# A change to a kernel

A Trainium2 kernel in raw Bass. Each change is traced through the code before it is run; then its result is given, and at the end why.

## The inputs

From the reference program:

~~~python
kernel_name = 'mk_early_fusion_d2_tok_img256_r4_3bea68'
~~~

The reference program's inputs, by name, type and shape:

~~~text
x: float32 [8, 3, 128, 128]
txt: float32 [8, 128, 64]
L0_tok_Wp: float32 [768, 64]
L0_tok_bp: float32 [64]
L0_tok_W1: float32 [2, 64]
L0_tok_b1: float32 [64]
L0_tok_W2: float32 [64, 64]
L0_tok_b2: float32 [64]
L0_attn_W_alpha: float32 [64, 64]
L0_attn_W_beta: float32 [64, 64]
L0_attn_W_unary: float32 [64, 64]
L0_attn_b_unary: float32 [64]
L0_attn_W_r: float32 [64, 64]
L0_ffn_ln1_w: float32 [64]
L0_ffn_ln2_w: float32 [64]
L0_ffn_wq: float32 [64, 64]
L0_ffn_wk: float32 [32, 64]
L0_ffn_wv: float32 [32, 64]
L0_ffn_wo: float32 [64, 64]
L0_ffn_router_w: float32 [8, 64]
L0_ffn_w1: float32 [8, 170, 64]
L0_ffn_w2: float32 [8, 64, 170]
L0_ffn_w3: float32 [8, 170, 64]
L1_attn_Wt: float32 [64, 32]
L1_attn_Wx: float32 [32, 64]
L1_attn_bh: float32 [32]
L1_attn_Wa: float32 [32, 1]
L1_attn_ba: float32 [1]
L1_ffn_Wr: float32 [64, 8]
L1_ffn_br: float32 [8]
L1_ffn_W1: float32 [8, 64, 128]
L1_ffn_b1: float32 [8, 128]
L1_ffn_W2: float32 [8, 128, 64]
L1_ffn_b2: float32 [8, 64]
L1_ffn_gamma: float32 [64]
L1_ffn_beta: float32 [64]
~~~

## The kernel

This version passes the check below. Parts that the changes do not touch are left out, as marked.

~~~python
from contextlib import ExitStack
import numpy as np
import concourse.bass as bass
from concourse import mybir
ALU = mybir.AluOpType
ACT = mybir.ActivationFunctionType
F32 = mybir.dt.float32
BF16 = mybir.dt.bfloat16
X = mybir.AxisListType.X
B = 8
CH, HW, PS = 3, 128, 16
NPS = HW // PS
NPATCH = NPS * NPS
TXT = 128
N = NPATCH + TXT
D = 64
P = N // 2
NT = 2 * B
TOK = B * N
KC = CH * PS * PS // 128
PAIRS = B // 2
CW = 2 * N
NH, NKV, HD = 4, 2, 16
NE, HID = 8, 170
HALL = NE * HID
MT = -(-HALL // 128)
MPAD = MT * 128
U = 32
IB = 128 // U
NCH = P // IB
RND = 8
FE = 128
CAP = float(-(-TOK * 5 // (4 * 8)))
NEG = -1e30
EARLY = 7
POOLED = 6
# ... lines 37 to 43 stand in the diff
    ROOT[_name] = _at
    _at += _n
W64 = {}
_at = 0
for _name, _n in (("Wa", D), ("Wb", D), ("Wu", D + 1), ("WrT", D), ("ln1", 1),
                  ("q", 128), ("k", 128), ("ks", 128), ("v", NKV * HD),
                  ("rw", NE), ("w13", HALL), ("e1", NE // 2 * FE), ("ln2", 1),
                  ("wt", U), ("wx", 3 * U), ("wr", NE)):
    W64[_name] = (_at, _n)
    _at += _n
NW64 = _at
C128 = {}
_at = 0
for _name, _n in (("qtab", N), ("cos", N), ("sin", N), ("neg", P), ("rank", NE), ("wo", D),
                  ("w2", MT * D), ("was", RND * U), ("ba", 1), ("bh", 1), ("b1", NE), ("gamma", D), ("beta", D),
# ... lines 59 to 63 left out
def early_fusion(nc, patches, wpatch, txt, w64_d, tok66, tok3, eye_d, c128_d, idb_d, sel_d, rep_d, mask_d, hot_d, out):
    qrows = nc.dram_tensor("qrows", (2, B, 3, P, U), BF16, kind="Internal").ap()
    with ExitStack() as ctx:
        def sb(name, shape, dt=F32):
            return ctx.enter_context(nc.sbuf_tensor(name, shape, dt))
        S = {n: ctx.enter_context(nc.semaphore(n)) for n in (
            "ld_x0", "ld_x1", "ld_txt", "ld_eye", "ld_w64", "ld_c", "ld_tok", "ld_b", "ld_hot", "ld_rep", "st_q", "ld_q0", "ld_q1", "ld_q2", "ld_q3", "st_out",
            "filled", "gc_ready", "gt_ready", "lnw_ready",
            "dve", "var", "rstd", "fo",
            "hid_mm", "hid", "emb_mm", "emb", "embT", "h0",
            "gmm",
# ... lines 75 to 81 stand in the diff
            "z4", "fT_mm", "fT", "msum", "rl_mm", "rl_max", "rl_exp", "ld_mm", "r2max", "r2exp", "p_less", "e2exp",
            "wd", "z5", "hb", "dg", "wB_mm", "wbc", "w2s", "w2p", "b2", "e1_mm", "gelu", "e2_mm", "oT",
            "o_mm", "y_mean", "y_unit", "y_out", "y_last")}
        w64 = sb("w64", [128, NW64])
        c128 = sb("c128", [128, NC128])
        eyes = sb("eyes", [128, NEYE])
        xP = sb("xP", [128, KC, B * NPATCH])
        wpT = sb("wpT", [128, KC, D])
        t66 = sb("t66", [D + 2, D])
# ... lines 91 to 97 stand in the diff
            at, n = W64[name]
            return w64[:, at + lo:at + (n if hi is None else hi)]
        def c(name):
            at, n = C128[name]
            return c128[:, at:at + n]
        ident = eyes[:, 0:128]
        H = sb("H", [P, NT, D])
        Z = sb("Z", [P, NT, D])
        Y = sb("Y", [P, NT, D])
        XH = sb("XH", [P, 2, NT, D])
        XN, HZ = XH[:, 0], XH[:, 1]
        XR = XH[:, :, :, :].rearrange("p a t d -> p (a t d)").rearrange("p (t a d) -> p t a d", a=2, d=D)
        V = XN
        stat = sb("stat", [P, NT, 6])
        mv = sb("mv", [P, NT, 2])
        rstd = sb("rstd", [P, NT])
        mhalf = sb("mhalf", [P, NT])
        r2 = sb("r2", [P, NT])
        dg = sb("dg", [P, NT])
        TA = sb("TA", [128, TOK])
        TB = sb("TB", [128, TOK])
        embS = sb("embS", [128, B * NPATCH])
        ZV = sb("ZV", [D, B * D])
        PB = sb("PB", [128, B, D])
        Vall = sb("Vall", [P, NT, NKV, 2 * HD])
        mT = sb("mT", [128, B, N])
        mx = sb("mx", [P, B, 2, 128])
        SP_ = sb("SP_", [128, 2, 2, NH, 3 * P])
        mask = sb("mask", [P, P], BF16)
        PT = SP_[0:P, 0]
        yT = sb("yT", [128, 2, N])
        yrec = sb("yrec", [128, 2, N])
        ones = sb("ones", [128, 128])
# ... lines 131 to 138 stand in the diff
        ym = sb("ym", [128, N])
        QA = up_sb[:, :, :, :].rearrange("p a b n -> p (a b n)")[:, 0:TOK]
        kcs = SP_[:, :, :, :, :].rearrange("p a b c d -> p (a b c d)")[:, 0:4 * CW].rearrange("p (i j n) -> p i j n", i=2, j=2)
        qp = sb("qp", [P, 2, B, 3, U], BF16)
        qr = sb("qr", [P, NT, U])
        kb = xP[0:3 * U, 0:3, :].rearrange("p k n -> p (k n)")
        khi = xP[0:3 * U, 3:5, :].rearrange("p k n -> p (k n)").bitcast(BF16)[:, 0:TOK]
        RH = sb("RH", [3 * U + 6, B, 2, N], BF16)
        LQ_ = sb("LQ_", [128, B, NCH, 128], BF16)
        LQ = LQ_[0:3 * U + 6]
        TH = SP_[:, :, :, :, :].rearrange("p a b c d -> p (a b c d)")[:, 0:12 * CW].rearrange("p (s j n) -> p s j n", s=4, j=3)
# ... lines 150 to 155 left out
        dgw = Vall[0:B].rearrange("p t k e -> p (t k e)")[:, 0:B * NE]
# ... lines 157 to 164 left out
        ps = ctx.enter_context(nc.psum_tensor("ps", [128, 8, 512], F32))
        def bank(i, rows, *dims):
# ... lines 167 to 169 left out
            v = ps[0:rows, i, 0:n]
# ... lines 171 to 175 left out
        chosen = bank(7, P, 4, NT * NE).rearrange("p k (t e) -> p k t e", t=NT)
        pr, oh = chosen[:, 0], chosen[:, 1:4]
        total = bank(2, P, NT)
        def mm(out_, lhsT, rhs, start=True, stop=True, **k):
            return nc.tensor.matmul(out_, lhsT, rhs, start=start, stop=stop, **k)
        def bc(ap, n):
            return ap.unsqueeze(2).to_broadcast([ap.shape[0], ap.shape[1], n])
        def after(eng, name, n):
            if not isinstance(n, int) or n > 0:
                eng.wait_ge(S[name], n)
        block = ctx.enter_context(nc.Block())
        @block.sync
        def _(sp):
# ... lines 189 to 191 left out
            sp.dma_start(H[NPATCH:P, 0:NT:2, :], txt[:, 0:P - NPATCH, :].rearrange("b p d -> p b d")
                         ).then_inc(S["ld_txt"], 16)
            sp.dma_start(H[:, 1:NT:2, :], txt[:, P - NPATCH:TXT, :].rearrange("b p d -> p b d")
# ... lines 195 to 199 left out
            for c0 in range(PAIRS):
                images = slice(2 * c0, 2 * c0 + 2)
# ... lines 202 to 216 left out
                for i in range(2):
                    sp.dma_start(out[2 * g:2 * g + 2, i * P:(i + 1) * P, :].rearrange("b p d -> p b d"),
                                 Y[:, 4 * g + i:4 * g + 4:2, :]).then_inc(S["st_out"], 16)
            sp.wait_ge(S["st_out"], 32 * PAIRS)
        @block.gpsimd
        def _(pool):
            pool.dma_start(idb[:, :], idb_d).then_inc(S["ld_b"], 16)
            pool.dma_start(sel[:, :], sel_d).then_inc(S["ld_b"], 16)
            pool.dma_start(mask[:, :], mask_d).then_inc(S["ld_b"], 16)
            pool.dma_start(RH[3 * U:3 * U + 6, :, :, :], hot_d).then_inc(S["ld_hot"], 16)
# ... lines 227 to 233 stand in the diff
                nc.gpsimd.memset(ap, value).then_inc(S["filled"], 1)
            pool.wait_ge(S["filled"], FILLS)
            def inv_root(name, g, of, tiles=4):
                pool.wait_ge(S["var"], ROOT[name] + g + 1)
                part = of[:, tiles * g:tiles * g + tiles]
                nc.gpsimd.tensor_tensor(part, part, mhalf[:, 0:tiles], ALU.pow).then_inc(S["rstd"], 1)
            for g in range(PAIRS):
                inv_root("z1", g, rstd)
            pool.wait_ge(S["z1"], PAIRS)
            nc.gpsimd.tensor_tensor(HZ[:, :, :], H[:, :, :], Z[:, :, :], ALU.add).then_inc(S["hz1"], 1)
# ... lines 244 to 246 left out
            inv_root("z2", 0, rstd, NT)
            for g in range(PAIRS):
                pool.wait_ge(S["rope_cs"], g + 1)
                nc.gpsimd.tensor_tensor(TB[:, g * CW:(g + 1) * CW], kcs[:, g % 2, 0, :], kcs[:, g % 2, 1, :], ALU.add
# ... lines 251 to 257 left out
            for b in range(B):
                causal(b)
                if b == 5:
                    inv_root("xr", 0, r2)
            for g in range(1, PAIRS):
                inv_root("xr", g, r2)
            for m in range(POOLED):
                pool.wait_ge(S["u3"], m + 1)
                nc.gpsimd.tensor_tensor(BW0[:, m, :], silu[:, m % 2, :], bw[:, m % 2, :], ALU.mult).then_inc(S["bw"], 1)
# ... lines 267 to 270 left out
            nc.gpsimd.tensor_tensor(H[:, :, :], H[:, :, :], c("beta")[0:P].unsqueeze(1).to_broadcast([P, NT, D]),
# ... lines 272 to 277 left out
            def last_sum(g):
                t = slice(4 * g, 4 * g + 4)
# ... lines 280 to 289 left out
        def _(act):
# ... lines 291 to 301 left out
            act.wait_ge(S["filled"], 5)
# ... lines 303 to 305 left out
            def feature_major(dst, done, ready):
                for g in range(PAIRS):
                    act.wait_ge(done, g + 1)
                    nc.scalar.copy(dst[0:D, g * CW:(g + 1) * CW], bank(g, D, CW)).then_inc(ready, 1)
            def rows_in(q):
                act.wait_ge(S["zT_mm"], q + 1)
                nc.scalar.copy(TA[0:D, q * CW:(q + 1) * CW], bank(q, D, CW)).then_inc(S["zT"], 1)
# ... lines 313 to 333 left out
            for g in range(PAIRS):
                act.wait_ge(S["xT_mm"], g + 1)
                nc.scalar.copy(TB[0:D, g * CW:(g + 1) * CW], bank(XB[g], D, CW)).then_inc(S["xT"], 1)
            act.wait_ge(S["v_mm"], 1)
            nc.scalar.copy(Vall[:, :, :, 0:HD].rearrange("p t k e -> p (t k) e"), bank(4, P, NT * NKV, HD)).then_inc(S["vall"], 1)
            for g in range(PAIRS):
                act.wait_ge(S["mT_mm"], g + 1)
                nc.scalar.copy(mT[:, 2 * g:2 * g + 2, :].rearrange("p b n -> p (b n)"), bank(4 + g, 128, CW)).then_inc(S["mT"], 1)
# ... lines 342 to 346 left out
            for b in range(B):
                act.wait_ge(S["st_mm"], b + 1)
                after(act, "y_mm", b - 1)
                nc.scalar.activation(PT[:, b % 2, :, :], ps[0:P, 0:NH, 0:3 * P], ACT.Exp, scale=HD ** -0.5
# ... lines 351 to 354 left out
            for g in range(PAIRS):
                act.wait_ge(S["rT_mm"], g + 1)
                nc.scalar.copy(TA[:, g * CW:(g + 1) * CW], bank(g, 128, CW)).then_inc(S["rT"], 1)
            act.wait_ge(S["lg_max"], 1)
            nc.scalar.activation(pr, lg[:, :, :], ACT.Exp).then_inc(S["lg_exp"], 1)
            def silu_of(g, m):
                rows = min(128, HALL - 128 * m)
                after(act, "bw", g * MT + max(m - 1, 0))
                nc.scalar.activation(silu[0:rows, m % 2, :], ps[0:rows, 3 * (m % 2), 0:CW],
                                     ACT.Silu).then_inc(S["silu"], 1)
            for m in range(MT):
# ... lines 366 to 372 stand in the diff
                    act.wait_ge(S["silu"], m + 1)
# ... lines 374 to 380 stand in the diff
                    if m == 1 and g > 1:
                        attention_rows(g - 2)
                    if m == 3 and g > 1:
                        biased_keys(g - 2)
            def out_ready(g):
                act.wait_ge(S["dn_mm"], g * MT + MT)
                nc.scalar.copy(ym[:, :], bank(6, 128, N)).then_inc(S["ym"], 1)
            def attention_rows(c0):
                act.wait_ge(S["aT_mm"], c0 + 1)
                nc.scalar.copy(TB[0:D, c0 * CW:(c0 + 1) * CW], bank(7, D, CW)).then_inc(S["aT"], 1)
            def biased_keys(c0):
                act.wait_ge(S["k_mm"], c0 + 1)
                nc.scalar.activation(kb[:, c0 * CW:(c0 + 1) * CW], bank(7, 3 * U, CW), ACT.Identity,
# ... lines 394 to 400 left out
            def tanhs(b):
                for r in range(RND):
                    act.wait_ge(S["bld_mm"], b * RND + (r + 1))
                    after(act, "al_mm", b * RND // 2 + r // 2 - 1)
                    nc.scalar.activation(TH[:, r % 4, :, :], ps[:, 3 * (r % 2):3 * (r % 2) + 3, 0:CW],
# ... lines 406 to 414 left out
            def last_features(g):
                act.wait_ge(S["fT_mm"], g + 1)
                nc.scalar.copy(TA[:, g * CW:(g + 1) * CW], bank(FT[g], 128, CW)).then_inc(S["fT"], 1)
# ... lines 418 to 421 left out
            def gelus(c0, experts):
                for e in experts:
                    n = c0 * NE + e
                    act.wait_ge(S["e1_mm"], n // 2 + 1)
                    nc.scalar.activation(G1[:, 2 * c0:2 * c0 + 2, e, :], ps[:, 2 * (n % 3):2 * (n % 3) + 2, 0:CW], ACT.Gelu,
# ... lines 427 to 435 left out
            def token_rows(g):
# ... lines 437 to 439 left out
                after(act, "o_mm", g - 1)
# ... lines 441 to 448 left out
        def _(dve):
            count = [0]
            def link(ins, base=0):
                count[0] += 1
                ins.then_inc(S["dve"], 1)
                dve.wait_ge(S["dve"], base + count[0])
# ... lines 455 to 469 left out
            def variance(g):
                t = slice(4 * g, 4 * g + 4)
                V_.tensor_scalar(rstd[:, t], mv[:, t, 1], 1e-5, None, ALU.add).then_inc(S["var"], 1)
            def standard(src, dst, factor, g):
                for t in range(4 * g, 4 * g + 4):
                    last = V_.tensor_scalar(dst[:, t, :], src[:, t, :], mv[:, t, 0:1], factor[:, t:t + 1],
                                            ALU.subtract, ALU.mult)
                return last
            def norm(src, dst, name, chunks=range(PAIRS)):
                ready = None
                for g in chunks:
                    n_stats = stats(src, g)
                    if ready is not None:
                        dve.wait_ge(S["rstd"], ROOT[name] + ready + 1)
                        standard(src, dst, rstd, ready).then_inc(S[name], 1)
# ... lines 485 to 489 left out
                standard(src, dst, rstd, ready).then_inc(S[name], 1)
            dve.wait_ge(S["embT"], 1)
            V_.tensor_copy(H[0:NPATCH, 0:NT:2, :], bank(5, NPATCH, B, D)).then_inc(S["h0"], 1)
            dve.wait_ge(S["h0"], 1)
            dve.wait_ge(S["ld_txt"], 32)
            def centred(g):
                t = slice(4 * g, 4 * g + 4)
                return marked(V_.tensor_tensor(Z[:, t, :], H[:, t, :], bc(mv[:, t, 0], D), ALU.subtract))
            def scaled(dst, factor, g):
                t = slice(4 * g, 4 * g + 4)
                return V_.tensor_tensor(dst[:, t, :], Z[:, t, :], bc(factor[:, t], D), ALU.mult)
# ... lines 501 to 516 left out
            def diagonal(half):
                t = slice(8 * half, 8 * half + 8)
                return marked(V_.tensor_reduce(dg[:, t], Y[:, t, :], axis=X, op=ALU.add))
            def own_values(half):
                t = slice(8 * half, 8 * half + 8)
# ... lines 522 to 532 left out
            def attended(q):
                t = slice(8 * q, 8 * q + 8)
                dve.wait_ge(S["lo_mm"], q + 1)
                link(V_.tensor_tensor(Y[:, t, :], bank(2 + q, P, 8, D), Y[:, t, :], ALU.subtract))
# ... lines 537 to 543 left out
            def second_stats(g):
                t = slice(4 * g, 4 * g + 4)
# ... lines 546 to 567 left out
            for g in range(PAIRS):
                dve.wait_ge(S["qk_mm"], g + 1)
                after(dve, "keys", g - 1)
                for j, (dst, tab) in enumerate(((QA[:, g * CW:(g + 1) * CW], "qtab"), (kcs[:, g % 2, 0, :], "cos"),
                                                (kcs[:, g % 2, 1, :], "sin"))):
                    last = V_.tensor_tensor(dst.rearrange("p (i n) -> p i n", i=2),
                                            ps[:, QK[g % 2] + j, 0:CW].rearrange("p (i n) -> p i n", i=2),
                                            c(tab).unsqueeze(1).to_broadcast([128, 2, N]), ALU.mult)
# ... lines 576 to 579 left out
            for b in range(B):
                dve.wait_ge(S["s_mm"], b + 1)
                bk = 4 - 4 * (b % 2)
                V_.tensor_reduce(head_columns(b, 0), ps[0:P, bk:bk + NH, 0:P], axis=X, op=ALU.max)
                V_.tensor_reduce(head_columns(b, 1), ps[0:P, bk:bk + NH, P:3 * P], axis=X, op=ALU.max).then_inc(S["nmax"], 1)
# ... lines 585 to 587 left out
            def mean_square(g):
                t = slice(4 * g, 4 * g + 4)
# ... lines 590 to 596 left out
            def router_input(g):
                t = slice(4 * g, 4 * g + 4)
                dve.wait_ge(S["rstd"], ROOT["xr"] + g + 1)
                for half in range(2):
                    last = V_.tensor_tensor(XR[:, t, half, :], Y[:, t, :], bc(r2[:, t], D), ALU.mult)
                last.then_inc(S["xr"], 1)
            def normalise(b):
                bk = 4 + b % 4
                dve.wait_ge(S["y_mm"], b + 1)
                V_.reciprocal(yrec[:, b % 2, :], ps[:, bk, N:2 * N]).then_inc(S["y_rec"], 1)
                dve.wait_ge(S["y_rec"], b + 1)
                after(dve, "pr_mm", b - 1)
                V_.tensor_tensor(yT[:, b % 2, :], ps[:, bk, 0:N], yrec[:, b % 2, :], ALU.mult).then_inc(S["y_sb"], 1)
            def residual(b):
                dve.wait_ge(S["z2"], 1)
                dve.wait_ge(S["pr_mm"], b + 1)
                V_.tensor_tensor(Y[:, 2 * b:2 * b + 2, :], ps[0:P, 4 + b % 4, 2 * N:2 * N + 2 * D].rearrange("p (t d) -> p t d", t=2),
# ... lines 614 to 630 left out
            dve.wait_ge(S["lg_mm"], 1)
            link(V_.tensor_reduce(sm[:, 0, :], bank(4, P, NT, NE), axis=X, op=ALU.max))
            V_.tensor_tensor(lg[:, :, :], bank(4, P, NT, NE), bc(sm[:, 0, :], NE), ALU.subtract).then_inc(S["lg_max"], 1)
            dve.wait_ge(S["lg_exp"], 1)
            link(V_.tensor_reduce(sm[:, 1, :], pr, axis=X, op=ALU.add))
            link(V_.reciprocal(sm[:, 1, :], sm[:, 1, :]))
            link(V_.tensor_tensor(pr, pr, bc(sm[:, 1, :], NE), ALU.mult))
            def unweighted(m):
                rows = min(128, HALL - 128 * m)
                dve.wait_ge(S["silu"], m + 1)
                V_.tensor_tensor(BW0[0:rows, m, :], silu[0:rows, m % 2, :], ps[0:rows, 3 * (m % 2) + 1, 0:CW],
                                 ALU.mult).then_inc(S["bw"], 1)
            rank = c("rank")[0:P].unsqueeze(1).to_broadcast([P, NT, NE])
            def first_max(src, work, dst, s):
# ... lines 645 to 648 left out
                link(V_.tensor_tensor(dst, work, bc(s, NE), ALU.is_equal))
            first_max(pr, oh[:, 0], picked[:, :, :], sm[:, 2, :])
            link(V_.scalar_tensor_tensor(oh[:, 1], picked[:, :, :], -2.0, pr, ALU.mult, ALU.add))
            first_max(oh[:, 1], oh[:, 2], oh[:, 2], sm[:, 3, :])
            link(V_.tensor_tensor(picked[:, :, :], picked[:, :, :], oh[:, 2], ALU.add))
            link(V_.tensor_tensor(pr, pr, picked[:, :, :], ALU.mult))
            link(V_.tensor_reduce(total, pr, axis=X, op=ALU.add))
            link(V_.tensor_scalar(sm[:, 0, :], total, 1e-9, None, ALU.add))
            link(V_.reciprocal(sm[:, 0, :], sm[:, 0, :]))
            link(V_.tensor_tensor(pr, pr, bc(sm[:, 0, :], NE), ALU.mult))
            def split3(src, hi, mid, lo, rest):
                link(V_.tensor_copy(hi, src))
# ... lines 661 to 667 stand in the diff
            def add_mixture(g):
                dve.wait_ge(S["ymT_mm"], g + 1)
                V_.tensor_tensor(H[:, bass.ds(g * 4, 4), :].rearrange("p (i h) d -> p i h d", i=2),
                                 H[:, bass.ds(g * 4, 4), :].rearrange("p (i h) d -> p i h d", i=2),
                                 bank(7, P, 2, 2, D).rearrange("p h i d -> p i h d"), ALU.add).then_inc(S["h2"], 1)
            def weighted_0(m):
                rows = min(128, HALL - 128 * m)
                dve.wait_ge(S["up_mm"], m + 1)
                after(dve, "dn_mm", max(m - 1, 0))
                V_.tensor_tensor(hh[0:rows, m % 2, :], BW0[0:rows, m, :], ps[0:rows, 3 * (m % 2) + 2, 0:CW],
                                 ALU.mult).then_inc(S["hh"], 1)
            def attention_queries(c0):
                images = slice(2 * c0, 2 * c0 + 2)
                dve.wait_ge(S["q_mm"], c0 + 1)
                qv = qp[:, :, images, :, :].rearrange("p h b a u -> p b h a u")
                split3(bank(7, P, 2, 2, U), qv[:, :, :, 0, :], qv[:, :, :, 1, :], qv[:, :, :, 2, :],
                       qr[:, 4 * c0:4 * c0 + 4, :].rearrange("p (b h) u -> p b h u", h=2)).then_inc(S["qp"], 1)
            def key_part(c0, part):
                cols = slice(c0 * CW, (c0 + 1) * CW)
                images = slice(2 * c0, 2 * c0 + 2)
# ... lines 688 to 690 left out
                if part == 0:
                    dve.wait_ge(S["kb"], c0 + 1)
                    marked(V_.tensor_copy(khi[:, cols], kb[:, cols]))
                if part == 1:
                    for s in range(2):
                        V_.tensor_copy(RH[0:U, images, s, :], pair(khi[0:U]))
                if part == 2:
                    marked(V_.tensor_tensor(kb[:, cols], kb[:, cols], khi[:, cols], ALU.subtract))
                if part == 3:
                    marked(V_.tensor_copy(khi[:, cols], kb[:, cols]))
                if part == 4:
                    for s in range(2):
                        V_.tensor_copy(RH[U:2 * U, images, s, :], pair(khi[U:2 * U]))
                if part == 5:
                    V_.tensor_tensor(RH[2 * U:3 * U, images, 0, :], pair(kb[2 * U:3 * U]), pair(khi[2 * U:3 * U]), ALU.subtract)
                if part == 6:
                    V_.tensor_tensor(RH[2 * U:3 * U, images, 1, :], pair(kb[2 * U:3 * U]), pair(khi[2 * U:3 * U]), ALU.subtract
                                     ).then_inc(S["kp"], 1)
            def keys(c0):
                for part in range(7):
                    key_part(c0, part)
            def gated(g):
                for m in range(MT):
                    rows = min(128, HALL - 128 * m)
                    bk = 3 * (m % 2)
                    dve.wait_ge(S["silu"], g * MT + (m + 1))
# ... lines 717 to 722 stand in the diff
                    if m == 5 and g > 1:
                        attention_queries(g - 2)
                    if g == PAIRS - 1:
                        key_part(0, m)
                    if m == 7:
                        add_mixture(g - 1)
                    if m == 8:
                        dve.wait_ge(S["h2"], g)
                        n_stats = stats(H, g - 1)
                    if m == 9:
# ... lines 733 to 740 left out
            dve.wait_ge(S["bw"], MT)
            for m in range(MT):
# ... lines 743 to 750 left out
            def shift_rows(b):
# ... lines 752 to 754 left out
                for k in range(2):
                    last = V_.tensor_scalar(AL[:, k, :], bank(6, 128, 2, N)[:, k, :], c("ba"), ast[:, k, 1:2],
                                            ALU.add, ALU.subtract)
# ... lines 758 to 763 left out
            def key_rows(b):
                dve.wait_ge(S["pt2_mm"], b + 1)
                rows = bank(7, P, 2, 256)
                V_.tensor_copy(PT2[:, :, 0:128], rows[:, :, 0:128])
                for odd in range(2):
                    last = V_.tensor_copy(
                        PT2[:, :, 128:N].rearrange("p t (k o q) -> p t k o q", o=2, q=IB)[:, :, :, odd, :],
                        rows[:, :, 128 + 64 * odd:N + 64 * odd].rearrange("p t (k o q) -> p t k o q", o=2, q=IB)[:, :, :, odd, :])
# ... lines 772 to 776 left out
            def feature_sums(g):
                dve.wait_ge(S["fT"], g + 1)
                return V_.tensor_reduce(ms[0:D, 2 * g:2 * g + 2],
                                        TA[0:D, g * CW:(g + 1) * CW].rearrange("p (b n) -> p b n", b=2), axis=X, op=ALU.add)
# ... lines 781 to 785 left out
            def ffn_input(g):
                dve.wait_ge(S["rstd"], ROOT["z4"] + g + 1)
                for t in range(4 * g, 4 * g + 4):
                    last = V_.tensor_scalar(XR[:, t, :, :], H[:, t, :].unsqueeze(1).to_broadcast([P, 2, D]), mv[:, t, 0:1],
                                            rstd[:, t:t + 1], ALU.subtract, ALU.mult)
# ... lines 791 to 819 left out
            V_.tensor_scalar(rt[:, 0, :], bank(7, B, NE), rs[:, 0:1], None, ALU.subtract).then_inc(S["rl_max"], 1)
# ... lines 821 to 829 left out
            V_.tensor_scalar(rt[:, 3, :], rt[:, 2, :], rs[:, 2:3], None, ALU.subtract).then_inc(S["r2max"], 1)
# ... lines 831 to 833 left out
            def first_max8(src, dst, s):
                link(V_.tensor_reduce(s, src, axis=X, op=ALU.max))
                link(V_.tensor_scalar(dst, src, s, None, ALU.is_equal))
                link(V_.tensor_tensor(dst, dst, c("rank")[0:B], ALU.mult))
                link(V_.tensor_reduce(rs[:, 4:5], dst, axis=X, op=ALU.max))
                link(V_.tensor_scalar(dst, dst, rs[:, 4:5], None, ALU.is_equal))
            link(V_.tensor_reduce(rs[:, 7:8], rt[:, 7, :], axis=X, op=ALU.max))
            V_.tensor_scalar(rt[:, 13, :], rt[:, 7, :], rs[:, 7:8], None, ALU.subtract).then_inc(S["p_less"], 1)
# ... lines 842 to 851 left out
            V_.tensor_tensor(dgw.rearrange("p (b e) -> p b e", b=B), rt[:, 12, :].unsqueeze(1).to_broadcast([B, B, NE]),
# ... lines 853 to 860 left out
            n_products = marked(V_.tensor_tensor(wb2[:, :, :], wBC[:, :, :], c("b2").unsqueeze(1).to_broadcast([128, B, NE]),
# ... lines 862 to 869 left out
            def with_residual(g):
                dve.wait_ge(S["o_mm"], g + 1)
                V_.tensor_tensor(Y[:, 4 * g:4 * g + 4, :].rearrange("p (i h) d -> p i h d", i=2),
                                 Z[:, 4 * g:4 * g + 4, :].rearrange("p (i h) d -> p i h d", i=2),
                                 ps[0:P, 6 + g % 2, N:N + 4 * D].rearrange("p (h i d) -> p i h d", h=2, i=2), ALU.add
                                 ).then_inc(S["fo"], 1)
            for g in range(PAIRS):
# ... lines 877 to 881 left out
                for t in range(4 * g, 4 * g + 4):
                    last = V_.scalar_tensor_tensor(Y[:, t, :], Y[:, t, :], mv[:, t, 0:1], c("gamma")[0:P],
                                                   ALU.subtract, ALU.mult)
# ... lines 885 to 888 left out
            for t in range(NT - 4, NT):
# ... lines 890 to 892 left out
        def _(pe):
            pe.wait_ge(S["ld_tok"], 48)
            mm(bank(0, D, NPATCH), t3[:, 0:D], t3[:, D:]).then_inc(S["hid_mm"], 1)
# ... lines 896 to 898 left out
            pe.wait_ge(S["filled"], 1)
            for k in range(KC):
                low = D * (k % 2)
                mm(ps[low:low + D, 4, 0:B * NPATCH], wpT[:, k, :], xP[:, k, :], start=(k < 2), stop=(k == KC - 1),
                   skip_group_check=True)
            mm(ps[0:D, 4, 0:B * NPATCH].rearrange("p (b n) -> p b n", b=B), t66[:, :],
               hid[:, :].unsqueeze(1).to_broadcast([D + 2, B, NPATCH]), start=False, stop=True,
# ... lines 906 to 908 left out
            for b in range(B):
                last = mm(bank(5, NPATCH, B, D)[:, b, :], embS[:, b * NPATCH:(b + 1) * NPATCH], eyes[:, 128:NEYE])
            last.then_inc(S["embT"], 1)
            pe.wait_ge(S["ld_w64"], 16)
            mm(bank(1, D, D), w("Wa")[0:D], w("Wb")[0:D])
            mm(bank(2, D + 1, D), w("Wu")[0:D], w("WrT")[0:D])
            mm(bank(3, D, D), w("Wb")[0:D], w("Wa")[0:D]).then_inc(S["gmm"], 1)
# ... lines 916 to 922 left out
            def keep_busy(n, bk=7):
                for _ in range(n):
                    mm(bank(bk, 128, 512), idb[:, :], idb[:, :].unsqueeze(1).to_broadcast([128, 4, 128]))
            def products(q):
# ... lines 927 to 929 left out
                for t in range(4):
                    a = (4 * q + t) * P
                    last = mm(bank(4 + q, P, 4, 2 * D)[:, t, :], TA[:, a:a + P], GC[:, :])
                last.then_inc(S["gv_mm"], 1)
            def summed(q):
                pe.wait_ge(S["v_sb"], q + 1)
                for t in range(4 * q, 4 * q + 4):
                    last = mm(bank(q // 2, D, 4, D)[:, t // 2 % 4, :], Z[:, t, :], V[:, t, :], start=(t % 2 == 0), stop=(t % 2 == 1))
                if q % 2:
                    last.then_inc(S["zv_mm"], 1)
            def through_weights(half):
                pe.wait_ge(S["zv"], half + 1)
                mm(bank(2 + half, D, 4 * D), GT[:, :], ZV[:, 4 * D * half:4 * D * (half + 1)]).then_inc(S["p_mm"], 1)
            def others(half):
                pe.wait_ge(S["p_sb"], half + 1)
                for t in range(8 * half, 8 * half + 8):
                    last = mm(bank(2 + half, P, 8, D)[:, t % 8, :], TA[:, t * P:(t + 1) * P], PB[:, t // 2, :])
# ... lines 947 to 971 left out
            def input_rows(g):
                pe.wait_ge(S["xn"], g + 1)
                after(pe, "xT", (0, 0, 0, 3)[g])
# ... lines 975 to 977 left out
            def queries_keys_values(g):
                pe.wait_ge(S["xT"], g + 1)
                for t in range(4 * g, 4 * g + 4):
                    last = mm(bank(4, P, NT, NKV * HD)[:, t, :], TB[:, t * P:(t + 1) * P], w("v"))
                if g == PAIRS - 1:
                    last.then_inc(S["v_mm"], 1)
                after(pe, "rope_cs", g - 1)
                for j, name in enumerate(("q", "k", "ks")):
                    last = mm(ps[:, QK[g % 2] + j, 0:CW], w(name), TB[:, g * CW:(g + 1) * CW])
# ... lines 987 to 996 left out
            def scores(b):
                bk = 4 - 4 * (b % 2)
                pe.wait_ge(S["keys"], b // 2 + 1)
                after(pe, "nmax", b - 1)
                for t in range(2):
                    for h in range(NH):
                        rows, a = slice(32 * h, 32 * h + 32), (2 * b + t) * P
                        mm(ps[0:P, bk + h, t * P:(2 * t + 1) * P], QA[rows, a:a + P], TB[rows, b * N:b * N + (t + 1) * P],
                           start=(t == 0), stop=False, skip_group_check=True)
                for t in range(2):
                    for h in range(NH):
                        last = mm(ps[0:P, bk + h, 2 * t * P:(2 * t + 1) * P], idb[0:P, 0:P], mask[:, :],
                                  start=False, skip_group_check=True)
                last.then_inc(S["s_mm"], 1)
            def maxima_to_rows(b):
                for t in range(2):
                    last = nc.tensor.transpose(ps[:, 4 + b // 2, (2 * (b % 2) + t) * P:(2 * (b % 2) + t + 1) * P],
# ... lines 1014 to 1027 left out
            def key_scores(b):
# ... lines 1029 to 1033 left out
                for part in range(2):
                    for k in range(2):
                        for h in range(NH):
                            rows = slice(32 * h, 32 * h + 32)
                            dst = ps[0:P, h, 2 * k * P:(2 * k + 2 - k) * P]
                            if part == 0:
                                mm(dst, TB[rows, b * N + k * P:b * N + (k + 1) * P], QA[rows, b * N + k * P:(b + 1) * N],
                                   start=(k == 0), stop=False, skip_group_check=True)
                            else:
                                last = mm(dst, c("neg")[rows], mT[rows, b, k * P:N], start=False, skip_group_check=True)
                last.then_inc(S["st_mm"], 1)
            def weigh(b):
                pe.wait_ge(S["p_sel"], b + 1)
                after(pe, "x2", b - 3)
                for v in range(2):
                    for k in range(2):
                        for h in range(NH):
                            weights = Vall[:, 2 * b + k, h // 2, :] if v == 0 else ones[0:P, 0:32]
                            last = mm(ps[32 * h:32 * h + 32, 4 + b % 4, v * N + k * P:(v + 1) * N], weights,
# ... lines 1053 to 1055 left out
            def project(b):
                pe.wait_ge(S["y_sb"], b + 1)
                for t in range(2):
                    last = mm(ps[0:P, 4 + b % 4, 2 * N + t * D:2 * N + (t + 1) * D], yT[:, b % 2, t * P:(t + 1) * P], c("wo"),
# ... lines 1060 to 1072 left out
            def router_rows(g):
                pe.wait_ge(S["xr"], g + 1)
# ... lines 1075 to 1077 left out
                last.then_inc(S["rT_mm"], 1)
            def logits(g):
                pe.wait_ge(S["rT"], g + 1)
                for t in range(4 * g, 4 * g + 4):
                    last = mm(bank(4, P, NT, NE)[:, t, :], TA[:, t * P:(t + 1) * P], w("rw"))
                if g == PAIRS - 1:
                    last.then_inc(S["lg_mm"], 1)
# ... lines 1085 to 1094 left out
            logits(3)
            def up(g, m):
                rows = min(128, HALL - 128 * m)
                bk = 3 * (m % 2)
                if isinstance(g, int) and g == 0 and m <= POOLED + 1:
                    after(pe, "u3", m - 1)
                else:
                    after(pe, "bw", g * MT + max(m - 1, 0))
                for k in range(2):
                    last = mm(ps[0:rows, bk + k, 0:CW], w("w13", 128 * m, 128 * m + rows)[64 * k:64 * k + 64],
                              TA[64 * k:64 * k + 64, g * CW:(g + 1) * CW])
# ... lines 1106 to 1113 stand in the diff
                if m == 0:
                    after(pe, "ym", g)
                w2 = c("w2").rearrange("p (m d) -> p m d", m=MT)[0:rows, m, :]
                for i in range(2):
                    last = mm(ps[64 * i:64 * i + 64, 6, 0:N], w2, hh[0:rows, m % 2, i * N:(i + 1) * N],
                              start=(m == 0), stop=(m == MT - 1), skip_group_check=True)
                last.then_inc(S["dn_mm"], 1)
            def to_tokens(g):
                pe.wait_ge(S["ym"], g + 1)
                for t in range(2):
                    last = nc.tensor.transpose(bank(7, P, 2, 2 * D)[:, t, :], ym[:, t * P:(t + 1) * P], ident)
                last.then_inc(S["ymT_mm"], 1)
            for m in range(MT):
                if m == 1:
                    pe.wait_ge(S["lg_max"], 1)
                if m == EARLY:
# ... lines 1130 to 1137 stand in the diff
                    keep_busy(6, 6)
            pe.wait_ge(S["wT"], 1)
            for m in range(MT):
                if m == 2:
                    keep_busy(6)
                if m >= 2:
                    down(0, m - 2)
                spread_weights(0, m)
            def attention_input(c0):
                pe.wait_ge(S["z3"], c0 + 1)
                for t in range(4):
                    last = nc.tensor.transpose(bank(7, D, 4, P)[:, t, :], Z[:, 4 * c0 + t, :], ident[0:P, 0:P])
                last.then_inc(S["aT_mm"], 1)
            def attention_keys(c0):
                pe.wait_ge(S["aT"], c0 + 1)
                mm(bank(7, 3 * U, CW), w("wx"), TB[:, c0 * CW:(c0 + 1) * CW]).then_inc(S["k_mm"], 1)
            def attention_products(c0):
                pe.wait_ge(S["kb"], c0 + 1)
                for t in range(4):
                    a = (4 * c0 + t) * P
                    last = mm(bank(7, P, 4, U)[:, t, :], TB[:, a:a + P], w("wt"))
                last.then_inc(S["q_mm"], 1)
# ... lines 1160 to 1171 stand in the diff
                        attention_keys(g - 2)
                    if m == 4 and g > 1:
                        attention_products(g - 2)
                    if m == 6:
                        after(pe, "qp", g - 1)
                        to_tokens(g - 1)
            for g in range(1, PAIRS):
                mixture(g)
            down(PAIRS - 1, MT - 2)
            down(PAIRS - 1, MT - 1)
# ... lines 1182 to 1185 left out
            def build(b, r):
                after(pe, "tanh", b * RND + (r - 1))
                for j in range(3):
                    last = mm(ps[:, 3 * (r % 2) + j, 0:CW],
# ... lines 1190 to 1192 left out
            def contract(b, r):
                pe.wait_ge(S["tanh"], b * RND + (r + 2))
                if r == 0:
                    after(pe, "amax", b)
                for k, n in ((0, 0), (0, 1), (0, 2), (0, 3), (0, 4), (0, 5), (1, 2), (1, 3), (1, 0), (1, 1), (1, 4), (1, 5)):
                    quadrant = (n + 2 * k) % 4 if n > 3 else n
                    j, half = n % 3, n // 3
                    last = mm(ps[32 * quadrant:32 * quadrant + 32, 6, N * (n // 4):N * (n // 4) + N], was[:, r + k, :],
# ... lines 1201 to 1210 left out
            def values(b):
                pe.wait_ge(S["pt2"], b + 1)
                for q in range(2):
                    for t in range(2):
                        last = mm(bank(7, P, 2, D)[:, q, :], PT2[:, t, q * P:(q + 1) * P],
# ... lines 1216 to 1256 left out
            def hidden(c0, e, pairs=range(2)):
                n = c0 * NE + e
                after(pe, "gelu", n - 1)
                for i in pairs:
                    g = 2 * c0 + i
                    pe.wait_ge(S["fT"], g + 1)
                    for k in range(2):
                        last = mm(ps[:, 2 * ((n + k) % 3) + i, 0:CW], w("e1", e // 2 * FE, (e // 2 + 1) * FE)[64 * k:64 * k + 64],
                                  TA[64 * k:64 * k + 64, g * CW:(g + 1) * CW])
                if pairs[-1] == 1:
                    last.then_inc(S["e1_mm"], 1)
            def mix(g, experts):
                if experts[0] == 0:
                    after(pe, "fo", g - 1)
# ... lines 1271 to 1275 left out
                for e in experts:
                    for i in range(2):
                        last = mm(ps[64 * i:64 * i + 64, 6 + g % 2, 0:N], W2S[:, 2 * g + i, e, :],
# ... lines 1279 to 1282 left out
            def mixed_to_tokens(g):
                pe.wait_ge(S["oT"], g + 1)
                for t in range(2):
                    last = nc.tensor.transpose(ps[0:P, 6 + g % 2, N + 2 * D * t:N + 2 * D * (t + 1)],
# ... lines 1287 to 1301 left out
            mm(bank(7, B, NE), ms[:, :], w("wr")).then_inc(S["rl_mm"], 1)
            pe.wait_ge(S["wd"], 1)
            mm(bank(6, B, NE), ones[0:B, 0:B], rt[:, 2, :]).then_inc(S["ld_mm"], 1)
# ... lines 1305 to 1308 left out
            mm(bank(7, 128, B * NE), ones[0:B, :], dgw).then_inc(S["wB_mm"], 1)
# ... lines 1310 to 1321 left out
_ARGS = ("patches", "wpatch", "txt", "w64", "tok66", "tok3", "eye", "c128", "idb", "sel", "rep", "mask", "hot")
def _layout(x, txt, L0_tok_Wp, L0_tok_bp, L0_tok_W1, L0_tok_b1, L0_tok_W2, L0_tok_b2, L0_attn_W_alpha,
# ... lines 1324 to 1327 left out
    f = np.float32
    a = np.asarray
    def zeros(*s):
        return np.zeros(s, f)
# ... lines 1332 to 1335 left out
    def heads(wt, per, halves):
        o = zeros(D, 128)
        for h in range(NH):
            rows = wt[(h // per) * HD:(h // per + 1) * HD]
            for n, swap in enumerate(halves):
                at = 32 * h + n * HD
                o[:, at:at + HD] = (np.concatenate([rows[HD // 2:], rows[:HD // 2]]) if swap else rows).T
        return o
    def rows128(top, below=None):
        o = zeros(128, top.shape[1])
# ... lines 1346 to 1352 left out
    cols = {"Wa": a(L0_attn_W_alpha), "Wb": a(L0_attn_W_beta),
            "Wu": np.concatenate([a(L0_attn_W_unary), a(L0_attn_b_unary)[:, None]], 1), "WrT": a(L0_attn_W_r).T,
# ... lines 1355 to 1357 left out
            "wt": a(L1_attn_Wt), "wx": np.concatenate([a(L1_attn_Wx).T] * 3, 1),
            "e1": e1[:, 0::2].reshape(D, NE // 2 * FE), "wr": a(L1_ffn_Wr)}
    below = {"w13": w3, "e1": e1[:, 1::2].reshape(D, NE // 2 * FE), "ln2": ln2, "wr": a(L1_ffn_br).reshape(1, NE)}
    d["w64"] = np.concatenate([rows128(cols[n], below.get(n)) for n in W64], 1)
    d["tok66"] = np.concatenate([a(L0_tok_W2), a(L0_tok_b2)[None], a(L0_tok_bp)[None]])
    gx, gy = np.meshgrid(np.arange(NPS), np.arange(NPS), indexing="ij")
    xy = np.stack([gx.ravel(), gy.ravel(), np.full(NPATCH, NPS - 1)]).astype(f) / f(NPS - 1)
    d["tok3"] = np.concatenate([np.concatenate([a(L0_tok_W1), a(L0_tok_b1)[None]]), xy], 1)
    inv = 1.0 / 10000.0 ** (np.arange(0, HD, 2, dtype=f) / HD)
    ang = np.outer(np.concatenate([inv, inv]).astype(f), np.arange(N, dtype=f)).astype(f)
    half = 2 * NH
    cos = np.tile(np.cos(ang), (half, 1))
    sin = np.tile(np.sin(ang) * np.where(np.arange(HD) < HD // 2, -1, 1)[:, None], (half, 1))
    first = (np.arange(128) % 32 < HD)[:, None]
    i = np.arange(P)
    d["mask"] = np.where(i[None] > i[:, None], NEG, 0).astype(f)
    wo = zeros(128, D)
    for h in range(NH):
        wo[32 * h:32 * h + HD] = a(L0_ffn_wo).T[HD * h:HD * (h + 1)]
    w2 = zeros(MPAD, D)
    w2[:HALL] = a(L0_ffn_w2).transpose(0, 2, 1).reshape(HALL, D)
    was = zeros(IB, U, RND, IB * RND)
    for r in range(RND):
        for q in range(IB):
            was[q, :, r, IB * r + q] = a(L1_attn_Wa)[:, 0]
    d["eye"] = np.concatenate([np.eye(128, dtype=f), np.tile(np.eye(D, dtype=f), (2, 1))], 1)
    cc = {"qtab": np.where(first, cos, sin), "cos": cos, "sin": sin,
          "neg": np.broadcast_to(np.where(np.arange(128) % 32 == 0, -1, 0)[:, None], (128, P)),
          "rank": np.broadcast_to(np.arange(NE, 0, -1).astype(f), (128, NE)), "wo": wo,
          "w2": w2.reshape(MT, 128, D).transpose(1, 0, 2).reshape(128, MT * D), "was": was.reshape(128, RND * U),
          "ba": np.broadcast_to(a(L1_attn_ba), (128, 1)), "bh": np.concatenate([a(L1_attn_bh)] * 4)[:, None],
          "b1": a(L1_ffn_b1).T, "gamma": np.broadcast_to(a(L1_ffn_gamma), (128, D)), "beta": np.broadcast_to(a(L1_ffn_beta), (128, D)),
          "e2": a(L1_ffn_W2).transpose(1, 0, 2).reshape(FE, NE * D), "b2": np.tile(a(L1_ffn_b2).T, (2, 1))}
    d["c128"] = np.concatenate([cc[n] for n in C128], 1).astype(f)
# ... lines 1392 to 1398 stand in the diff
    hot[0, :, :, 0], hot[1, :, :, 1] = 1, 1
    d["hot"] = hot.reshape(6, B, 2, N)
    return {k: np.ascontiguousarray(v) for k, v in d.items()}
def kernel(**inputs):
    import concourse.bacc as _bacc
    from concourse.bass_utils import run_bass_kernel_spmd as _run
    nc = _bacc.Bacc("TRN2", target_bir_lowering=False, num_devices=1)
    d = _layout(**inputs)
    arrays, args = {}, []
    for name in _ARGS:
        arrays[f"in_{name}_dram"] = d[name]
# ... lines 1410 to 1415 left out
~~~

## The check

Each version is built for the chip and then run in the instruction-level simulator with its race detector on. The run must end, and the outputs must be finite and agree with the reference within bounds. A version can fail by a data race, a semaphore race, a deadlock, NaN or inf, wrong values, a read of memory that it has not written, or a refusal by the build. The simulator fills memory that was never written with NaN and refuses most reads of bytes that still belong to an earlier tile.

## Change 1, to the kernel above

~~~diff
--- before.py
+++ after.py
@@ -37,7 +37,7 @@
 FT = (3, 4, 5, 6)
 QK = (5, 0)
 XB = (0, 1, 3, 3)
-FILLS = 12
+FILLS = 13
 ROOT = {}
 _at = 0
 for _name, _n in (("z1", PAIRS), ("xn", PAIRS), ("z2", 1), ("xr", PAIRS), ("z3", PAIRS), ("z4", PAIRS), ("y", PAIRS)):
@@ -75,7 +75,7 @@
             "z1", "zT_mm", "zT", "gv_mm", "v_sb", "zv_mm", "zv", "p_mm", "p_sb", "lo_mm", "hz1", "h1",
             "xn", "z2", "xT_mm", "xT", "v_mm", "vall", "qk_mm", "rope_cs", "keys", "s_mm", "nmax", "mT_mm", "mT",
             "st_mm", "p_exp", "p_sel", "sq", "mx0", "y_mm", "y_rec", "y_sb", "pr_mm", "x2",
-            "xr", "rT_mm", "rT", "lg_mm", "lg_max", "lg_exp", "wp3", "wT_mm", "wT", "up0_mm", "u3", "up_mm", "silu", "bw", "hh",
+            "xr", "rT_mm", "rT", "lg_mm", "lg_max", "lg_exp", "wp3", "wT_mm", "wT", "up0_mm", "u3", "up1_mm", "up_mm", "silu", "bw", "hh",
             "dn_mm", "ym", "ymT_mm", "h2",
             "z3", "aT_mm", "aT", "q_mm", "k_mm", "qp", "kb", "kp", "bld_mm", "tanh", "al_mm", "amax", "aexp", "pn",
             "pt2_mm", "pt2", "c_mm", "h3",
@@ -91,7 +91,7 @@
         t3 = sb("t3", [3, D + NPATCH])
         hid = sb("hid", [D + 2, NPATCH])
         idb = sb("idb", [128, 128], BF16)
-        sel = sb("sel", [3 * NE, MPAD], BF16)
+        sel = sb("sel", [128, MPAD], BF16)
         GT = sb("GT", [D, D])
         GC = sb("GC", [128, 2 * D])
         def w(name, lo=0, hi=None):
@@ -131,8 +131,8 @@
         lg = sb("lg", [P, NT, NE])
         picked = sb("picked", [P, NT, NE])
         sm = sb("sm", [P, 4, NT])
-        wp3 = sb("wp3", [P, NT, 3, NE], BF16)
-        wT = sb("wT", [3 * NE, TOK], BF16)
+        wp3 = sb("wp3", [P, NT, 2, 64], BF16)
+        wT = sb("wT", [128, TOK], BF16)
         up_sb = sb("up_sb", [128, 3, 2, CW])
         silu, bw, hh = up_sb[:, 0], up_sb[:, 1], up_sb[:, 2]
         BW0 = SP_[:, :, :, :, :].rearrange("p a b c d -> p (a b c d)")[:, 0:MT * CW].rearrange("p (m n) -> p m n", m=MT)
@@ -227,7 +227,7 @@
             fills = [(hid[D:D + 2, :], 1.0), (mhalf[:, :], -0.5), (GC[D:128, :], 0.0),
                      (TA[D:128, :], 0.0), (TA[D:D + 1, :], 1.0), (PB[D:128, :, :], 0.0), (TB[D:128, :], 0.0),
                      (TB[D:D + 1, :], 1.0), (ms[D:128, :], 0.0), (ms[D:D + 1, :], 1.0), (ones[:, :], 1.0),
-                     (Vall[:, :, :, :], 0.0)]
+                     (Vall[:, :, :, :], 0.0), (wp3[:, :, :, :], 0.0)]
             for n, (ap, value) in enumerate(fills):
                 if n:
                     pool.wait_ge(S["filled"], n)
@@ -366,7 +366,7 @@
                 if m == EARLY:
                     act.wait_ge(S["wT_mm"], 1)
                     nc.scalar.copy(wT[:, :].rearrange("p (a b) -> p a b", a=2),
-                                   ps[0:3 * NE, 5:7, :].bitcast(BF16)[:, :, 0:TOK // 2]).then_inc(S["wT"], 1)
+                                   ps[:, 5:7, :].bitcast(BF16)[:, :, 0:TOK // 2]).then_inc(S["wT"], 1)
                 act.wait_ge(S["up0_mm"], m + 1)
                 silu_of(0, m)
                 if m < POOLED:
@@ -374,7 +374,7 @@
                     nc.scalar.copy(bw[:, m % 2, :], ps[:, 3 * (m % 2) + 1, 0:CW]).then_inc(S["u3"], 1)
             def silus(g):
                 for m in range(MT):
-                    act.wait_ge(S["up_mm"], g * MT + (m + 1))
+                    act.wait_ge(S["up1_mm"], (g - 1) * MT + (m + 1))
                     silu_of(g, m)
                     if m == 1:
                         out_ready(g - 1)
@@ -661,7 +661,15 @@
                 link(V_.tensor_tensor(rest, src, hi, ALU.subtract))
                 link(V_.tensor_copy(mid, rest))
                 return V_.tensor_tensor(lo, rest, mid, ALU.subtract)
-            split3(pr, wp3[:, :, 0, :], wp3[:, :, 1, :], wp3[:, :, 2, :], oh[:, 0]).then_inc(S["wp3"], 1)
+            def twice(ap):
+                return ap.unsqueeze(2).to_broadcast([P, NT, 2, NE])
+            hi, mid, lo = (wp3[:, :, :, a * NE:(a + 1) * NE] for a in range(3))
+            rest = oh[:, 0]
+            dve.wait_ge(S["filled"], FILLS)
+            link(V_.tensor_copy(hi, twice(pr)))
+            link(V_.tensor_tensor(rest, pr, hi[:, :, 0, :], ALU.subtract))
+            link(V_.tensor_copy(mid, twice(rest)))
+            V_.tensor_tensor(lo, twice(rest), mid, ALU.subtract).then_inc(S["wp3"], 1)
             dve.wait_ge(S["bw"], POOLED)
             for m in range(POOLED, MT):
                 unweighted(m)
@@ -717,6 +725,7 @@
                     V_.tensor_tensor(bw[0:rows, m % 2, :], silu[0:rows, m % 2, :], ps[0:rows, bk + 1, 0:CW],
                                      ALU.mult).then_inc(S["bw"], 1)
                     dve.wait_ge(S["bw"], g * MT + (m + 1))
+                    dve.wait_ge(S["up_mm"], g * MT + (m + 1))
                     after(dve, "dn_mm", g * MT + max(m - 1, 0))
                     V_.tensor_tensor(hh[0:rows, m % 2, :], bw[0:rows, m % 2, :], ps[0:rows, bk + 2, 0:CW],
                                      ALU.mult).then_inc(S["hh"], 1)
@@ -1106,8 +1115,9 @@
                 return last
             def spread_weights(g, m):
                 rows = min(128, HALL - 128 * m)
-                mm(ps[0:rows, 3 * (m % 2) + 2, 0:CW], sel[:, 128 * m:128 * m + rows],
-                   wT[:, g * CW:(g + 1) * CW]).then_inc(S["up_mm"], 1)
+                part = slice(64 * (m % 2), 64 * (m % 2) + 3 * NE)
+                mm(ps[0:rows, 3 * (m % 2) + 2, 0:CW], sel[part, 128 * m:128 * m + rows],
+                   wT[part, g * CW:(g + 1) * CW]).then_inc(S["up_mm"], 1)
             def down(g, m):
                 rows = min(128, HALL - 128 * m)
                 pe.wait_ge(S["hh"], g * MT + (m + 1))
@@ -1130,8 +1140,8 @@
                     pe.wait_ge(S["wp3"], 1)
                     pe.wait_ge(S["ld_b"], 48)
                     for t in range(NT):
-                        dst = ps[0:3 * NE, 5 + t // 8, :].bitcast(BF16)[:, (t % 8) * P:(t % 8 + 1) * P]
-                        last = nc.tensor.transpose(dst, wp3[:, t, :, :].rearrange("p a e -> p (a e)"), idb[0:P, 0:P])
+                        dst = ps[:, 5 + t // 8, :].bitcast(BF16)[:, (t % 8) * P:(t % 8 + 1) * P]
+                        last = nc.tensor.transpose(dst, wp3[:, t, :, :].rearrange("p k x -> p (k x)"), idb[0:P, 0:P])
                     last.then_inc(S["wT_mm"], 1)
                 up(0, m).then_inc(S["up0_mm"], 1)
                 if m == 1:
@@ -1160,12 +1170,17 @@
             def mixture(g):
                 down(g - 1, MT - 2)
                 for m in range(MT):
-                    up(g, m)
+                    up(g, m).then_inc(S["up1_mm"], 1)
                     if m == 0:
                         down(g - 1, MT - 1)
+                    if m % 2:
+                        after(pe, "hh", g * MT + m - 1)
+                        spread_weights(g, m - 1)
+                        spread_weights(g, m)
+                    if m == MT - 1:
+                        spread_weights(g, m)
                     if m >= 2:
                         down(g, m - 2)
-                    spread_weights(g, m)
                     if m == 1 and g > 1:
                         attention_input(g - 2)
                     if m == 2 and g > 1:
@@ -1392,7 +1407,10 @@
     d["idb"] = np.eye(128).astype(f)
     owner = np.full(MPAD, -1)
     owner[:HALL] = np.arange(HALL) // HID
-    d["sel"] = np.concatenate([owner[None] == np.arange(NE)[:, None]] * 3).astype(f)
+    sel = zeros(128, MPAD)
+    for at in (0, 64):
+        sel[at:at + 3 * NE] = np.concatenate([owner[None] == np.arange(NE)[:, None]] * 3)
+    d["sel"] = sel
     halves = (np.tile(np.eye(U), (3, IB * NCH)) * 0x3F80).astype(np.uint16)
     d["rep"] = halves.view(f)
     hot = np.zeros((2, 3, B, 2, N), f)
~~~

### Trace

1. The diff, hunk by hunk.
 - FILLS goes from 12 to 13.
 - A semaphore `up1_mm` is added.
 - `sel` becomes [128, MPAD].
 - `wp3` becomes [P, NT, 2, 64] and `wT` becomes [128, TOK].
 - A Pool fill of `wp3` is added.
 - The ACT copy into `wT` takes all 128 partitions of banks 5 and 6.
 - `silus` waits on `up1_mm`.
 - `split3(pr, ...)` becomes doubled writes of hi, mid and lo.
 - `gated` gains a wait on `up_mm`.
 - `spread_weights` picks partitions 0:24 or 64:88 by the parity of m.
 - The transposes write 128 partitions.
 - `mixture` increments `up1_mm` and pairs the spreads ahead of `down`.
 - The host fills `sel` at rows 0 and 64.

2. Constants: N=192, P=96, CW=384, NT=16, TOK=1536, MT=11, HALL=1360, 3*NE=24. The last m is 10, with 80 rows.

3. Fills: the printed list has 13 entries, with `(wp3[:, :, :, :], 0.0)` last. Each memset after the first waits for `filled` at n, so value 13 means that all are done. DVE waits for `filled` 13 before `hi` is written, so the memset cannot land on top of the weights. The unused columns 24:64 of each half hold zeros, so the 128-column transpose reads no unwritten bytes.

4. Space: `wp3` grows from 768 to 4096 bytes per partition. `sel` and `wT` keep their bytes per partition, because fewer partitions still reserve the full width. Several tensors are in lines left out, so the total cannot be formed.

5. DVE weights: `twice(pr)` is [96,16,2,8] with a zero step in the third dim, and `hi` has steps 128, 64, 1. That is three free dims, as in `add_mixture`. `tensor_tensor(rest, pr, hi[:, :, 0, :])` has one PSUM input, and so has the `lo` subtraction, within the one-PSUM-input rule of the Trainium skill's PSUM page. The first three instructions are linked, so each result is complete before it is read. `lo` raises `wp3`, and PE waits for that. This closes.

6. Transposes: t=0..7 go to bank 5 and t=8..15 to bank 6, bf16 columns 0:768. The input [96,128] gives an output [128,96]. The ACT copy reads 2 x 768 columns on 128 partitions, all written by `wT_mm`. Could the new partitions 24:128 of these banks have a late reader? `residual` reads banks 4 to 7, but it precedes `wp3` on DVE, and PE waits for `wp3`. During the loop `up` uses banks 0, 1, 3 and 4. `keep_busy(6, 6)` comes at m=1 on PE, before the transposes at m=7. This closes.

7. Spread operands: the weight columns 64k to 64k+23 of `wp3` become partitions 0:24 and 64:88 of `wT`, and the host fills `sel` at the same rows. Both operands start at 0 or at 64, legal row starts. Even m writes bank 2 from row tile 0, odd m writes bank 5 from row tile 64, so two different row tiles do not meet in one bank.

8. Counts in `mixture(g)`: odd m emits m-1 and m, giving 0,1 | 2,3 | 4,5 | 6,7 | 8,9. Then m=10 emits 10, an even index, so it is not emitted twice. That gives 11 increments of `up_mm` in ascending order. The wait `g * MT + (m + 1)` in `gated` therefore matches. `up1_mm` rises by 11 per g from g=1, and ACT waits for `(g - 1) * MT + (m + 1)`, which matches.

9. Deadlock: take g=1, m=1. `up(1,1)` waits for `bw` 11, already complete from g=0. The added wait is `hh` 11, and those `hh` need downs already issued. At m=5 the added wait is `hh` g*11+4, that is hh(3). Its spread was issued at m=3, and its `dn_mm` need, down(1), was also issued at m=3. `up(6)` needs bw(4), which follows hh(3) on DVE. At m=6 `qp` comes from DVE after hh(5), whose spread was issued at m=5. No cycle appears.

10. Does each spread wait for the last reader of its bank? The reader is
 `hh[...] = bw * ps[0:rows, bk + 2, 0:CW]`, which raises `hh` to g*MT+m+1.
 Before the change `down(g, m - 2)`, which waits for `hh` g*MT+m-1, stood ahead of `spread_weights(g, m)`. It now comes after.
 - m=1: `after(pe, "hh", g * MT)` covers hh(9) and hh(10) of g-1. Good.
 - m=5: `hh` ≥ g*11+4 covers hh(3), the reader of bank 5, and hh(2), the reader of bank 2. Good.
 - m=9: `hh` ≥ g*11+8 covers hh(7) and hh(6), for spreads 9 and 8. Good.
 - m=10: the `m % 2` branch is skipped, and `if m == MT - 1: spread_weights(g, m)` has no wait of its own. It writes bank 2, last read by hh(8), which needs `hh` ≥ g*11+9.

11. Could an earlier PE wait cover hh(8)? The last `hh` waits ahead of it are the one at m=9 and the one in `down(g, 7)`, both g*11+8, which stop at hh(7). `up(g, 10)` waits for `bw` ≥ g*11+9, that is bw(8). On DVE bw(8) is the instruction before hh(8), so this wait is met before hh(8) starts. `down(g, 8)` carries the needed wait, but it stands after the spread in the same iteration. Nothing orders the write with the read.

12. Timeline for g=1: `bw` reaches 20. DVE goes on to hh(8), reading 80 or 128 rows of bank 2. PE, released by the same increment, runs the two matmuls of up(10) and then spread(10) into bank 2, partitions 0:80, columns 0:384. This is an overlapping unordered read and write, and a same-bank access by two engines, which the Trainium skill's PSUM page calls a collision. It recurs for g=2 and g=3.

13. The other places close, and no earlier fault is seen. The missing order between spread(g,10) and hh(8) is present on every schedule, so the race detector should report it; wrong values would only be a consequence.

Verdict before the run: it fails with a data race (chance of passing: 4 in 100).

### Result

The version failed with a data race.

~~~text
PsumBankConflict: PSUM bank conflict (core 0): DVE READ(ps) and the earlier PE WRITE(ps) both use PSUM bank 2, partitions 0-31, and nothing orders them: the earlier instruction is PE instruction #751 and engine DVE is only synchronized with PE instructions through #745.
Prior Instruction I-2861 :  PE Matmult out=[dt.float32@ps_set+1024:[[4096, 80], [1, 384]]] in=[dt.bfloat16@wT_set+384:[[1536, 24], [1, 384]], dt.bfloat16@sel_set+1280:[[1408, 24], [1, 80]]] start_tensor_calc=True stop_tensor_calc=True tile_size=(32, 128) tile_position=(0, 0)  update:S[up_mm]++1
Current Instruction I-1243 : DVE TensorTensor wait:S[dn_mm]>=18 out=[dt.float32@up_sb_set+1536:[[2304, 128], [1, 384]]] in=[dt.float32@up_sb_set+768:[[2304, 128], [1, 384]], dt.float32@ps_set+1024:[[4096, 128], [1, 384]]] op=AluOpType.mult  update:S[hh]++1
~~~

## Trying a fix

Steps 10 and 11 found this fault. PE #751 is spread(1,10), writing 80 partitions of bank 2; the DVE read waiting for `dn_mm` 18 is hh(8). The repair must make PE wait for `hh` g*11+9 before the last spread.

~~~diff
--- before.py
+++ after.py
@@ -1179,4 +1179,5 @@
                         spread_weights(g, m)
                     if m == MT - 1:
+                        after(pe, "hh", g * MT + m - 1)
                         spread_weights(g, m)
                     if m >= 2:
~~~

With m=10 the wait is for `hh` g*11+9, the increment of hh(8), so bank 2 is free before PE writes it. `down(g, 8)` in the same iteration waits for the same value; hh(8) needs only spread(8), issued at m=9, and down(6), issued at m=8, so no deadlock arises. No count or space changes. The remaining risk is a second fault after PE #751, in the later mixtures or in left-out lines. Chance of passing: 91 in 100.

The patched version failed with a data race.

~~~text
RaceCondition: Single-core race (core 0)
WRITE(up_sb) without proper synchronization with prior op READ(up_sb) which is DVE instruction #247, but this WRITE is only synchronized with DVE instructions through #246.
Prior Instruction I-1268 : DVE TensorTensor wait:S[dn_mm]>=20 out=[dt.float32@up_sb_set+1536:[[2304, 80], [1, 384]]] in=[dt.float32@up_sb_set+768:[[2304, 80], [1, 384]], dt.float32@ps_set+1024:[[4096, 80], [1, 384]]] op=AluOpType.mult  update:S[hh]++1
Current Instruction I-1273 : DVE TensorTensor wait:S[silu]>=23 out=[dt.float32@up_sb_set+768:[[2304, 128], [1, 384]]] in=[dt.float32@up_sb_set:[[2304, 128], [1, 384]], dt.float32@ps_set+512:[[4096, 128], [1, 384]]] op=AluOpType.mult  update:S[bw]++1
~~~

### A second try, on top of the first

The first fault is gone, and another that it hid now shows. The prior read is hh(1,10), from `bw[:, 0]`; the write waiting for `silu` 23 is bw(2,0), into the same half. MT is odd, so both indices are even and no other `bw` product stands between. `silus` now waits for `up1_mm`, raised by up(2,0). Ahead of it stands only down(1,9), which waits for `hh` 21. Before change 1, `up_mm` came after down(1,10) and its wait for `hh` 22. The swap to `up1_mm` set this off; g=3 has it too. For m of 1 or more, the earlier wait on `bw` already covers the last reader. DVE must wait for `hh` before its `bw` product; a wait there leaves the early silu in place.

~~~diff
--- before.py
+++ after.py
@@ -723,4 +723,5 @@
                     bk = 3 * (m % 2)
                     dve.wait_ge(S["silu"], g * MT + (m + 1))
+                    dve.wait_ge(S["hh"], g * MT + max(m - 1, 0))
                     V_.tensor_tensor(bw[0:rows, m % 2, :], silu[0:rows, m % 2, :], ps[0:rows, bk + 1, 0:CW],
                                      ALU.mult).then_inc(S["bw"], 1)
~~~

At m=0 the wait is for `hh` g*11, all products of g-1, so hh(1,10) is complete before bw(2,0) writes. From m=2 on it is for g*11+m-1, the count at hh(m-2). DVE has issued each counted product before it waits, and they need nothing later from it, so there is no deadlock. No memory or count changes. A further order once carried by `up_mm` may be missing in left-out lines. Chance of passing: 86 in 100.

The patched version passed the check.

The run confirms both waits together, in the simulator and not on a chip. The patch cures both faults and keeps the pairing and `up1_mm`. From m=1 its wait on `hh` adds no order, since the `bw` wait covers the reader. In the first forecast, "hh(8) needs only spread(8)" and down(6) is false: it also waits for bw(8). In the second cause, "only down(1,9)" is false: earlier downs stand ahead too, and up(2,0) itself waits for `bw` 22, the increment of bw(1,10). That product comes just before hh(1,10) on DVE, so the order stops at DVE #246.

## Why change 1 failed

The first rule is in the Trainium skill's PSUM page: TensorE and VectorE must not use one bank and quadrant at once, so the PE write needs a wait that covers the product that last reads the bank. Before change 1 `down(g, m - 2)`, with its wait on `hh`, stood ahead of `spread_weights(g, m)` and gave that order.

The second rule is the check's own: a VectorE write over bytes that an earlier VectorE instruction reads must be ordered by a wait that covers that read or by an explicit drain. `silus` gave this by waiting for `up_mm`, which PE raised after `down(g - 1, MT - 1)`.

A chip would be exposed to the first fault too: overlap raises `PSUM_COLLISION`, and the weights could be replaced before they are read. How often that happens is not run. For the second fault only the check's rule was tested: both instructions are in VectorE's in-order queue, and no run here shows that a chip would go wrong.

The trace in hindsight. The forecast was right. Steps 10 and 11 decided it: they found the spread without a guard and showed that no wait ahead of it covers the read.

Step 12 is loose in "reading 80 or 128 rows": for m=8, min(128, 1360-1024) is 128, and the message prints 128 for the read; 80 belongs to the write.

Step 13 says too much in "The other places close". Step 8 matched the counts of `up1_mm`, but no step asked what order the old wait on `up_mm` had carried. The run of the first try showed that order missing at m=0, between the last `hh` product of g-1 and the next write of `bw[:, 0]`. The first message had stopped the run in g=1, before that place.

Step 4 rested on left-out lines for the space total; the patched version passed, so the space suffices.

To carry over. When PSUM writes are paired under one guard, check the odd trip left over: find the last reader of its bank and require, ahead of the write, a wait on that reader's own increment or on one ordered after it, since a wait on the product before it does not cover the read. When a wait moves to an earlier semaphore, list every order that the old one carried, the turn from one group to the next included.
